# A change to a kernel

A Trainium2 kernel in raw Bass. Each change is traced through the code before it is run; then its result is given, and at the end why.

## The inputs

From the reference program:

~~~python
kernel_name = 'mk_xattn_seq_d1_seqx_r2_71ac46'
~~~

The reference program's inputs, by name, type and shape:

~~~text
x: float32 [16, 1024, 512]
ctx_1024: float32 [16, 64, 512]
mask_BxSxS2_ik1: int32 [16, 1024, 64]
L0_xattn_Wq: float32 [512, 1024]
L0_xattn_bq: float32 [1024]
L0_xattn_Wk: float32 [512, 1024]
L0_xattn_bk: float32 [1024]
L0_xattn_Wv: float32 [512, 1024]
L0_xattn_bv: float32 [1024]
L0_xattn_Wo: float32 [1024, 512]
L0_xattn_bo: float32 [512]
L0_xattn_gamma: float32 [512]
L0_xattn_beta: float32 [512]
~~~

## The kernel

This version passes the check below. Parts that the changes do not touch are left out, as marked.

~~~python
from contextlib import ExitStack
import concourse.bass as bass
from concourse import mybir
F32 = mybir.dt.float32
F16 = mybir.dt.float16
BF16 = mybir.dt.bfloat16
I32 = mybir.dt.int32
ALU = mybir.AluOpType
ACT = mybir.ActivationFunctionType
AX = mybir.AxisListType
P = 128
B, T, D = 16, 1024, 512
H, DK, NK = 16, 64, 64
HD = H * DK
HK = H * NK
DC = D // P
NP = HD // P
GB = 2
NG = B // GB
TT = 512
UB = T // TT
UNITS = GB * UB
NU = B * UB
TB = TT // P
KC = GB * NK
GT = NP * DC // 2
UT = NP * GB
QU = 4
FT = GT + UT
SBANKS, GBANKS, OBANKS, RBANKS = 2, 4, 4, 3
EARLY = NP // 2
W_SCALE, CTX_SCALE, X_SCALE = 64.0, 4.0, 4.0
K_SCALE, G_SCALE = 8.0, 16.0
V_SCALE, U_SCALE, P_SCALE = 32.0, 64.0, 1024.0
MASKED = -1.0e30
TINY, LN_EPS = 1e-15, 1e-5
COPIES = 3
def build(nc, xT, x, ctxT, maskT, wk, wqT, wv, wo, bk, bq, bv, bo, gamma, beta,
          sel_sum_d, sel_bc_d, part_d, out):
    scores_d = nc.dram_tensor("scores", (NU - UB, P, NP * TT), F32, kind="Internal").ap()
    u_d = nc.dram_tensor("u_halves", (B, P, NP * 2 * D), F16, kind="Internal").ap()
    with ExitStack() as ctx:
        def sb(name, shape, dt=F32, scope=ctx):
            return scope.enter_context(nc.sbuf_tensor(name, shape, dt))
        s32 = sb("s32", [P, 2, NP, TT])
        sel_sum, sel_bc = sb("sel_sum", [P, NP // 2, 32]), sb("sel_bc", [P, NP, 2, P], BF16)
        least = sb("least", [P, 1])
        score_max, key_max, neg_max = sb("score_max", [P, 1]), sb("key_max", [P, 1]), sb("neg_max", [P, 1])
        scores_phase(nc, xT, ctxT, maskT, wk, wqT, wv, wo, bk, bq, bv, sel_bc_d, scores_d, u_d,
                     s32, sel_bc, score_max, least)
        output_phase(nc, x, scores_d, u_d, bo, gamma, beta, sel_sum_d, part_d, out,
                     s32, sel_sum, sel_bc, score_max, least, key_max, neg_max)
def split_product(pe, out, lhs, rhs, first, last):
    (lhs_hi, lhs_lo), (rhs_hi, rhs_lo) = lhs, rhs
    pe.matmul(out, lhs_hi, rhs_hi, start=first, stop=False)
    pe.matmul(out, lhs_hi, rhs_lo, start=False, stop=False)
    return pe.matmul(out, lhs_lo, rhs_hi, start=False, stop=last)
def add_product(pe, out, lhs, rhs):
    (lhs_hi, lhs_lo), (rhs_hi, rhs_lo) = lhs, rhs
    pe.matmul(out, lhs_hi, rhs_hi, start=False, stop=False, skip_group_check=True)
    pe.matmul(out, lhs_hi, rhs_lo, start=False, stop=False, skip_group_check=True)
    return pe.matmul(out, lhs_lo, rhs_hi, start=False, stop=False, skip_group_check=True)
def project_heads(pe, banks, w_hi, w_lo, ctx_hi, ctx_lo, ready, pairs=range(NP)):
    for p in pairs:
        o = banks[p // 4][:, (p % 4) * KC:(p % 4 + 1) * KC]
        cols = slice(p * P, (p + 1) * P)
        for c in range(DC):
            mm = split_product(pe, o, (w_hi[:, c, cols], w_lo[:, c, cols]),
                               (ctx_hi[:, c, :], ctx_lo[:, c, :]), c == 0, c == DC - 1)
        if p % 4 == 3:
            mm.then_inc(ready, 1)
def rows_of(h):
    return slice(h * DK, (h + 1) * DK)
def of_head(kv, h, rows):
    return kv[rows_of(rows), :, :, h, :].rearrange("r p b k -> r (p b) k")
def projected(kv32, h):
    return kv32[rows_of(h), :, :].rearrange("r p (b k) -> r (p b) k", b=GB)
def split_heads(dve, kv_lo, kv_hi, kv32, scale, done):
    for h in range(2):
        dve.scalar_tensor_tensor(of_head(kv_lo, h, h), projected(kv32, h), scale, of_head(kv_hi, h, h),
                                 ALU.mult, ALU.subtract).then_inc(done, 1)
def fold_head_outputs(pe, bank, kv_hi, kv_lo, wo2, p, b):
    for k, half in enumerate((kv_hi, kv_lo)):
        for h in range(2):
            mm = pe.matmul(bank[rows_of(h), :], half[:, p, b, h, :], wo2[:, p, h, :],
                           start=(k == 0), stop=(k == 1), skip_group_check=True)
    return mm
def scores_phase(nc, xT, ctxT, maskT, wk, wqT, wv, wo, bk, bq, bv, sel_bc_d, scores_d, u_d,
                 s32, sel_bc, score_max, least):
    with ExitStack() as ctx:
        def sb(name, shape, dt=F32):
            return ctx.enter_context(nc.sbuf_tensor(name, shape, dt))
        def sem(name):
            return ctx.enter_context(nc.semaphore(name))
        def bank(name):
            return ctx.enter_context(nc.psum_tensor(name, [P, 512], F32))
# ... lines 97 to 134 left out
        def chunk(i):
            return weights[i // 4][i % 4]
        def weight_parts(i):
            c, w32_i = i % 4, staging(i)
            if i // 4 in (0, 2):
                hi, lo = (wk_hi, wk_lo) if i < 4 else (wv_hi, wv_lo)
                yield hi[:, c, :], lo[:, c, :], w32_i
            else:
                w2 = wq2 if i < 8 else wo2
                for h in range(2):
                    yield (*(w2[rows_of(rows), 2 * c:2 * c + 2, h, :] for rows in (h, 1 - h)),
                           w32_i[rows_of(h), :].rearrange("r (p d) -> r p d", p=2))
        def staging(i):
            if i < 8:
                return s32[:, i // 4, 2 * (i % 4):2 * (i % 4) + 2, :].rearrange("r p t -> r (p t)")
            return w32[:, i % 2, :]
        def w_loaded(i):
            return (w_in[i], 16) if i < 8 else (staged_in[i % 2], 16 * ((i - 8) // 2 + 1))
        split_behind = [{0: 8, 1: 9, 2: 10, 3: 11, 5: 12, 7: 13}, {1: 14, 3: 15}]
        quad_behind = [{}, {6: 0}, {1: 1, 4: 2, 7: 3}, {}]
        def u_tile(g, q, j):
            return g * FT + GT + QU * q + j, QU * q + j
        def u_half(q, j, half):
            return u_out[:, q % 2, j // 2, j % 2, half, :]
        block = ctx.enter_context(nc.Block())
        @block.sync
        def _(sp):
            def load_weight(i):
                if i >= 10:
                    sp.wait_ge(w_lo_done, i - 1)
                sp.dma_start(staging(i), chunk(i)).then_inc(w_loaded(i)[0], 16)
            def load_sel():
                sp.wait_ge(w_lo_done, 16)
                for i in range(2):
                    sp.dma_start(w32[:, i, :], sel_bc_d[i]).then_inc(w_loaded(16 + i)[0], 16)
            def load_ctx(g):
                sp.dma_start(ctx32[:, :, :], ctxT[:, :, bass.ds(g * KC, KC)].rearrange("c p k -> p c k"))\
                  .then_inc(ctx_in, 16)
            def load_x(n, b, u):
                sp.wait_ge(x_lo_done, n + 1)
                sp.dma_start(x32[:, u % 2, :, :],
                             xT[bass.ds(b, 1), :, :, (u % 2) * TT:(u % 2 + 1) * TT]
                             .rearrange("a c p t -> p (a c) t")).then_inc(x_in[u % 2], 16)
            def load_mask(b):
                sp.wait_ge(mask_ready, b + 1)
                for h in range(2):
                    sp.dma_start(mask32[h * NK:(h + 1) * NK, :],
                                 maskT[bass.ds(b, 1), :, :].rearrange("a k t -> (a k) t")).then_inc(mask_in, 16)
            def store_scores(n, u):
                sp.wait_ge(s_masked, (n + 2) * NP)
                sp.dma_start(scores_d[bass.ds(n, 1), :, :].rearrange("a p n -> p (a n)"),
                             s32[:, u % 2, :, :].rearrange("r p t -> r (p t)")).then_inc(s_stored[u % 2], 16)
            def store_u(g, q):
                for b in range(GB):
                    sp.wait_ge(f_lo_done, g * FT + GT + QU * q + 2 * (b + 1) + GBANKS)
                    sp.dma_start(u_d[bass.ds(g * GB + b, 1), :, 4 * q * D:4 * (q + 1) * D].rearrange("a p n -> p (a n)"),
                                 u_out[:, q % 2, b, :, :, :].rearrange("r p k d -> r (p k d)"))\
                      .then_inc(u_stored[q % 2], 16)
# ... lines 193 to 195 left out
            for half, w in enumerate((bk, bv)):
                sp.dma_start(bkv[:, half, :], w).then_inc(small_in, 16)
            sp.dma_start(bq32[:, :], bq).then_inc(small_in, 16)
            for i in range(8):
# ... lines 200 to 203 left out
            def group(g, first, last):
                if first:
                    load_weight(8)
                    load_weight(9)
                load_mask(g * GB + 1)
                if not last:
                    sp.wait_ge(ctx_lo_done, g + 1)
                    load_ctx(g + 1)
                for u in range(UNITS):
                    if not (last and u >= UNITS - 2):
                        load_x(g * UNITS + u + 2, g * GB + (u + 2) // UB, u)
                    if u == 2 and not last:
                        load_mask(g * GB + 2)
                    for i in {0: range(10, 14), 1: range(14, 16)}.get(u, ()) if first else ():
                        load_weight(i)
                    if first and u == 2:
                        load_sel()
                    if u == 1:
                        store_u(g, 0)
                    if u == 2:
                        store_u(g, 1)
                        store_u(g, 2)
                    if not (last and u >= UNITS - UB):
                        store_scores(g * UNITS + u, u)
                    if u == 2:
                        store_u(g, 3)
# ... lines 230 to 237 left out
        def _(pe):
            pe.sem_inc(s_summed, 2 * NP)
            def project_keys(g):
                pe.wait_ge(ctx_lo_done, g + 1)
                pe.wait_ge(kv32_done, 2 * g * NP)
                project_heads(pe, ps_k, wk_hi, wk_lo, ctx_hi, ctx_lo, kv_summed)
            def project_values(g, first):
                pe.wait_ge(c_ready, g + 1)
                if first:
                    pe.wait_ge(w_lo_done, 12)
                project_heads(pe, ps_k, wv_hi, wv_lo, ctx_hi, ctx_lo, kv_summed)
            def bias(g, pairs):
                for p in pairs:
                    for b in range(GB):
                        o = ps_k[0][:, 2 * (GB * p + b):2 * (GB * p + b) + 2]
                        for k, half in enumerate((kv_hi, kv_lo)):
                            mm = pe.matmul(o, half[:, p, b, :, :].rearrange("r h k -> r (h k)"), bq2[:, p, :],
                                           start=(k == 0), stop=(k == 1))
                if p == NP - 1:
                    mm.then_inc(c_summed, 1)
            def fold_q(g, p):
                if p == 0:
                    pe.wait_ge(kv_hi_done, 8 * g + 4)
                    pe.wait_ge(kv_lo_done, 4 * g + 2)
                for i in (2 * p, 2 * p + 1):
# ... lines 263 to 265 left out
                    for j in range(2):
                        cols = slice((2 * dp + j) * P, (2 * dp + j + 1) * P)
                        for h in range(2):
                            for k, half in enumerate((kv_hi, kv_lo)):
                                mm = pe.matmul(tile[:, j, :, h, :], wq2[:, p, h, cols], half[:, p, :, h, :],
                                               start=(k == 0), stop=(k == 1))
                    mm.then_inc(f_summed, 1)
            def fold_o(g, q, first):
                if q == 0:
                    pe.wait_ge(kv_hi_done, 8 * g + 8)
                    pe.wait_ge(kv_lo_done, 4 * g + 4)
                if first:
                    pe.wait_ge(w_lo_done, 13 + q)
                for j in range(QU):
                    i, f = u_tile(g, q, j)
                    pe.wait_ge(f_lo_done, i + 1)
                    fold_head_outputs(pe, ps_f[f % GBANKS], kv_hi, kv_lo, wo2, 2 * q + j % 2, j // 2)\
                        .then_inc(f_summed, 1)
            def scores(g, u, first):
                n, b = g * UNITS + u, u // UB
                pe.wait_ge(x_lo_done, n + 3)
                for p in range(NP):
                    if u == 0 and p < NP - EARLY:
                        fold_q(g, EARLY + p)
                    if u == 0:
                        pe.wait_ge(f_lo_done, g * FT + 2 * p + 2 + GBANKS)
                    pe.wait_ge(s_out, n * NP + p + 1)
                    for c in range(DC):
                        mm = split_product(pe, ps_s[p % SBANKS][:, :],
                                           (g_hi[:, p, c, b, :], g_lo[:, p, c, b, :]),
                                           (x_hi[:, u % 2, c, :], x_lo[:, u % 2, c, :]), c == 0, c == DC - 1)
                    mm.then_inc(s_summed, 1)
                    if p in quad_behind[u]:
                        fold_o(g, quad_behind[u][p], first)
            def group(g, first, last):
                for p in range(EARLY):
                    fold_q(g, p)
                    bias(g, (2 * p, 2 * p + 1))
                for u in range(UNITS):
                    scores(g, u, first)
                    if u == 0:
                        project_values(g, first)
                    if u == 2 and not last:
                        project_keys(g + 1)
# ... lines 310 to 319 left out
        def _(act):
            act.sem_inc(s_out, SBANKS)
            def split_weight(i):
                act.wait_ge(*w_loaded(i))
                for hi, _, w in weight_parts(i):
                    rounded = act.activation(hi, w, ACT.Copy, scale=W_SCALE)
                rounded.then_inc(w_hi_done, 1)
            def split_ctx(g):
                act.wait_ge(ctx_in, 16 * (g + 1))
                if not (isinstance(g, int) and g == 0):
                    act.wait_ge(kv_summed, 4 * g)
                act.activation(ctx_hi[:, :, :], ctx32[:, :, :], ACT.Copy, scale=CTX_SCALE).then_inc(ctx_hi_done, 1)
            def round_x(g, u):
                act.wait_ge(x_in[u % 2], g * (8 * UNITS) + 16 * (u // 2 + 1))
                act.wait_ge(s_summed, (g * UNITS + u + 1) * NP)
                act.activation(x_hi[:, u % 2, :, :], x32[:, u % 2, :, :], ACT.Copy, scale=X_SCALE)\
                   .then_inc(x_hi_done, 1)
            def kv_out(i, half):
                if not (isinstance(i, int) and i == 0):
                    act.wait_ge(kv_lo_done, 2 * i)
                for p in range(NP):
                    if p % 4 == 0:
                        act.wait_ge(kv_summed, 2 * i + p // 4 + 1)
                    act.activation(kv32[:, p, :], ps_k[p // 4][:, (p % 4) * KC:(p % 4 + 1) * KC], ACT.Identity,
                                   bias=bkv[:, half, p:p + 1], scale=1 / (W_SCALE * CTX_SCALE)).then_inc(kv32_done, 1)
            def round_kv(i, scale, other):
                if not other:
                    act.wait_ge(kv32_done, NP * (i + 1))
                for h in range(2):
                    rows = 1 - h if other else h
                    act.activation(of_head(kv_hi, h, rows), projected(kv32, h), ACT.Copy, scale=scale)\
                       .then_inc(kv_hi_done, 1)
            def round_g(g, p):
                if p == 0:
                    act.wait_ge(s_summed, (g * UNITS + 2) * NP)
                for i in (2 * p, 2 * p + 1):
                    dp = i % 2
                    act.wait_ge(f_summed, g * FT + i + 1)
                    act.activation(g_hi[:, p, 2 * dp:2 * dp + 2, :, :].rearrange("r c b k -> r (c b k)"),
                                   ps_f[i % GBANKS][:, :], ACT.Copy, scale=G_SCALE / (W_SCALE * K_SCALE))\
                       .then_inc(f_hi_done, 1)
            def round_u(g, q, first):
                if not (first and q < 2):
                    act.wait_ge(u_stored[q % 2], 32 * (2 * g + q // 2))
                for j in range(QU):
                    i, f = u_tile(g, q, j)
                    act.wait_ge(f_summed, i + 1)
                    act.activation(u_half(q, j, 0), ps_f[f % GBANKS][:, :], ACT.Copy,
                                   scale=U_SCALE / (W_SCALE * V_SCALE)).then_inc(f_hi_done, 1)
            def copy_sel(i):
                act.wait_ge(*w_loaded(16 + i))
                act.activation(sel_bc[:, 4 * i:4 * i + 4, :, :].rearrange("r p t k -> r (p t k)"),
                               w32[:, i, :], ACT.Copy)
            def scores_out(g, u, first, last):
# ... lines 374 to 384 left out
                for p in range(NP):
# ... lines 386 to 389 left out
                    act.activation(s32[:, u % 2, p, :], ps_s[p % SBANKS][:, :], ACT.Identity, bias=c_bias[:, k:k + 1],
                                   scale=1 / (G_SCALE * X_SCALE)).then_inc(s_out, 1)
                    if u == 1 and p < 2:
                        round_kv(2 * g + 1, V_SCALE, p == 1)
# ... lines 394 to 405 left out
            def group(g, first, last):
                for p in range(EARLY):
                    round_g(g, p)
                for u in range(UNITS):
                    scores_out(g, u, first, last)
# ... lines 411 to 426 left out
        def _(dve):
# ... lines 428 to 436 left out
            def split_weight(i):
                dve.wait_ge(w_hi_done, i + 1)
                for hi, lo, w in weight_parts(i):
                    split = dve.scalar_tensor_tensor(lo, w, W_SCALE, hi, ALU.mult, ALU.subtract)
                split.then_inc(w_lo_done, 1)
            def split_ctx(g):
                dve.wait_ge(ctx_hi_done, g + 1)
                dve.scalar_tensor_tensor(ctx_lo[:, :, :], ctx32[:, :, :], CTX_SCALE, ctx_hi[:, :, :],
                                         ALU.mult, ALU.subtract).then_inc(ctx_lo_done, 1)
            def split_x(g, u):
                dve.wait_ge(x_hi_done, g * UNITS + u + 1)
                dve.scalar_tensor_tensor(x_lo[:, u % 2, :, :], x32[:, u % 2, :, :], X_SCALE, x_hi[:, u % 2, :, :],
                                         ALU.mult, ALU.subtract).then_inc(x_lo_done, 1)
            def split_kv(i, scale):
                dve.wait_ge(kv_hi_done, 4 * i + 2)
                split_heads(dve, kv_lo, kv_hi, kv32, scale, kv_lo_done)
            def split_g(g, p):
                for i in (2 * p, 2 * p + 1):
                    dp = i % 2
                    at = lambda a: a[:, p, 2 * dp:2 * dp + 2, :, :].rearrange("r c b k -> r (c b k)")
                    dve.wait_ge(f_hi_done, g * FT + i + 1)
                    dve.scalar_tensor_tensor(at(g_lo), ps_f[i % GBANKS][:, :], G_SCALE / (W_SCALE * K_SCALE), at(g_hi),
                                             ALU.mult, ALU.subtract).then_inc(f_lo_done, 1)
            def split_u(g, q):
                for j in range(QU):
                    i, f = u_tile(g, q, j)
                    dve.wait_ge(f_hi_done, i + 1)
                    dve.scalar_tensor_tensor(u_half(q, j, 1), ps_f[f % GBANKS][:, :], U_SCALE / (W_SCALE * V_SCALE),
                                             u_half(q, j, 0), ALU.mult, ALU.subtract).then_inc(f_lo_done, 1)
            def bias(g):
                dve.wait_ge(c_summed, g + 1)
                dve.wait_ge(s_out, g * UNITS * NP + SBANKS)
                for h in range(2):
                    c = ps_k[0][rows_of(h), 0:2 * NP * GB].rearrange("r (n h) -> r n h", h=2)[:, :, h]
                    scaled = dve.tensor_scalar(c_bias[rows_of(h), :], c, 1 / (W_SCALE * K_SCALE), None, ALU.mult)
                scaled.then_inc(c_ready, 1)
            def mask(g, j):
                b = g * GB + j
                dve.wait_ge(mask_in, 32 * (b + 1))
                dve.tensor_scalar(mask_add[:, j % GB, :], mask32[:, :], -MASKED, MASKED, ALU.mult, ALU.add)\
                   .then_inc(mask_ready, 1)
                dve.wait_ge(mask_ready, b + 2)
                dve.tensor_reduce(mask_min[:, :], mask_add[:, j % GB, :], axis=AX.X, op=ALU.min).then_inc(least_steps, 1)
                dve.wait_ge(least_steps, 2 * b + 2)
                dve.tensor_tensor(least[:, :], least[:, :], mask_min[:, :], ALU.min).then_inc(least_steps, 1)
            def raise_max(k, p):
                dve.wait_ge(s_masked, k + NP)
                dve.wait_ge(max_steps, k + 2)
                dve.tensor_tensor(score_max[:, :], score_max[:, :], tile_max[:, (p + 1) % 2:(p + 1) % 2 + 1],
                                  ALU.max).then_inc(max_steps, 1)
            def mask_scores(g, u, first, last):
                n, j, t0 = g * UNITS + u, u // UB, (u % UB) * TT
                for p in range(NP):
                    if u == 0 and p < NP - EARLY:
                        split_g(g, EARLY + p)
                    dve.wait_ge(s_out, n * NP + p + 1 + SBANKS)
                    raise_max(n * NP + p, p)
                    dve.tensor_tensor_reduce(s32[:, u % 2, p, :], s32[:, u % 2, p, :], mask_add[:, j, t0:t0 + TT],
# ... lines 495 to 510 left out
            def group(g, first, last):
                for p in range(EARLY):
                    split_g(g, p)
                bias(g)
                for u in range(UNITS):
                    mask_scores(g, u, first, last)
            split_ctx(0)
            dve.wait_ge(bq_done, 2)
            for h in range(2):
                dve.scalar_tensor_tensor(bq2[rows_of(1 - h), :, h], bq32[rows_of(h), :], W_SCALE,
                                         bq2[rows_of(h), :, h], ALU.mult, ALU.subtract).then_inc(bq_done, 1)
            dve.wait_ge(zeroed, 1)
            for i in range(8):
# ... lines 524 to 526 left out
            mask(0, 0)
            group(0, True, False)
            with dve.Fori(1, NG - 1) as g:
                group(g, False, False)
            group(NG - 1, False, True)
            raise_max(NU * NP, NP)
def output_phase(nc, x, scores_d, u_d, bo, gamma, beta, sel_sum_d, part_d, out,
                 s32, sel_sum, sel_bc, score_max, least, key_max, neg_max):
    HT = TT // 2
    with ExitStack() as ctx:
        def sb(name, shape, dt=F32):
            return ctx.enter_context(nc.sbuf_tensor(name, shape, dt))
        def sem(name):
            return ctx.enter_context(nc.semaphore(name))
        def bank(name):
            return ctx.enter_context(nc.psum_tensor(name, [P, 512], F32))
        u2 = sb("u2", [P, 2, NP, 2, D], F16)
        p_hi, p_lo = sb("p_hi", [P, 2, NP, TT], F16), sb("p_lo", [P, 2, NP, TT], F16)
        y32 = sb("y32", [P, UNITS, TB, D])
        gamma_b, beta_b, bo_b = sb("gamma_b", [P, D]), sb("beta_b", [P, D]), sb("bo_b", [P, D])
        part = sb("part", [P, 2])
        den = sb("den", [P, HT])
        r_hi, r_mid, r_all = sb("r_hi", [P, HT], BF16), sb("r_mid", [P, HT], BF16), sb("r_all", [P, 2, HT], BF16)
        stats, mean_var = sb("stats", [P, TB, 6]), sb("mean_var", [P, TB, 2])
        var_eps, rstd, shift = sb("var_eps", [P, TB]), sb("rstd", [P, TB]), sb("shift", [P, TB])
        minus_half, ln_eps = sb("minus_half", [P, 1]), sb("ln_eps", [P, 1])
        ps_sum = bank("ps_sum")
        r32, rest = ps_sum[:, HT:2 * HT], ps_sum[:, 0:HT]
        ps_bc = [bank(f"ps_bc{i}") for i in range(RBANKS)]
        ps_o = [bank(f"ps_o{i}") for i in range(OBANKS)]
        sum_in, affine_in, consts_done = sem("sum_in"), sem("affine_in"), sem("consts_done")
        key_max_done, max_local, max_global, max_done = (sem(n) for n in (
            "key_max_done", "max_local", "max_global", "max_done"))
        s_in = [sem(f"s_in{i}") for i in range(2)]
        u_in = [sem(f"u_in{i}") for i in range(2)]
        x_in = [sem(f"xres_in{i}") for i in range(UNITS)]
        exp_done, e_summed = sem("exp_done"), sem("e_summed")
        den_done, r_done, r_hi_done = sem("den_done"), sem("r_done"), sem("r_hi_done")
        rest_done, r_mid_done, r_all_done = sem("rest_done"), sem("r_mid_done"), sem("r_all_done")
        r_spread, p_scaled = sem("r_spread"), sem("p_scaled")
        p_hi_done, p_lo_done = sem("p_hi_done"), sem("p_lo_done")
        o_written = sem("o_written")
        o_summed, y_added, mean_done = sem("o_summed"), sem("y_added"), sem("mean_done")
        eps_added, rstd_done, shift_done = sem("eps_added"), sem("rstd_done"), sem("shift_done")
        normed, scaled, shifted, bo_filled = sem("normed"), sem("scaled"), sem("shifted"), sem("bo_filled")
        y_stored = [sem(f"y_stored{i}") for i in range(UNITS)]
        spread_at = {(0, 2): 0, (0, 5): 1, (1, 0): 2, (1, 3): 3, (1, 6): 4, (2, 1): 5, (2, 4): 6, (2, 7): 7}
        sums_at = (1, 7)
        def tokens(a, b, u):
            t0 = (u % UB) * TT
            return a[bass.ds(b, 1), t0:t0 + TT, :].rearrange("a (n p) d -> p (a n) d", p=P)
        block = ctx.enter_context(nc.Block())
        @block.sync
        def _(sp):
            def load_scores(n, u):
                sp.wait_ge(p_scaled, (n - 1) * NP)
                sp.dma_start(s32[:, u % 2, :, :].rearrange("r p t -> r (p t)"),
                             scores_d[bass.ds(n - UB, 1), :, :].rearrange("a p n -> p (a n)"))\
                  .then_inc(s_in[u % 2], 16)
            def load_x(g, u):
                s = u % UNITS
                sp.wait_ge(y_stored[s], 16 * g + 16 * (u // UNITS) + 16)
                sp.dma_start(y32[:, s, :, :], tokens(x, g * GB + u // UB, u)).then_inc(x_in[s], 16)
            def load_u(half, place):
                sp.dma_start(u2[:, half, :, :, :].rearrange("r p k d -> r (p k d)"),
                             u_d[bass.ds(place, 1), :, :].rearrange("a p n -> p (a n)")).then_inc(u_in[half], 16)
            def store_y(g, u):
                sp.wait_ge(shifted, (g * UNITS + u + 1) * TB)
                sp.dma_start(tokens(out, g * GB + u // UB, u % UNITS), y32[:, u % UNITS, :, :])\
                  .then_inc(y_stored[u % UNITS], 16)
            for i in range(UNITS):
                sp.sem_inc(y_stored[i], 16)
            sp.dma_start(sel_sum[:, :, :], sel_sum_d).then_inc(sum_in, 16)
            sp.dma_start(part[:, :], part_d).then_inc(sum_in, 16)
            load_u(0, B - 1)
            for to, of in ((gamma_b, gamma), (beta_b, beta), (bo_b, bo)):
                sp.dma_start(to[:, :], of.rearrange("(a d) -> a d", a=1).to_broadcast([P, D])).then_inc(affine_in, 16)
            load_x(0, 0)
            load_x(0, 1)
            def group(g, first, last):
                for u in range(UNITS):
                    if not (last and u >= UNITS - 2):
                        load_scores(g * UNITS + u + 2, u)
                        load_x(g, u + 2)
                    if u % UB == 0 and not (last and u == UB):
                        if not (first and u == 0):
                            sp.wait_ge(o_summed, (g * UNITS + u) * TB + 2 * TB)
                        load_u(1 - u // UB, g * GB + u // UB)
                    if not (first and u == 0):
                        store_y(g, u - 1)
            group(0, True, False)
            with sp.Fori(1, NG - 1) as g:
                group(g, False, False)
            group(NG - 1, False, True)
            for t in range(TB):
                sp.wait_ge(shifted, NU * TB - TB + t + 1)
                sp.dma_start(tokens(out, B - 1, UNITS - 1)[:, t, :], y32[:, UNITS - 1, t, :])\
                  .then_inc(y_stored[UNITS - 1], 16)
            for i in range(UNITS - 1):
                sp.wait_ge(y_stored[i], 16 + 16 * NG)
            sp.wait_ge(y_stored[UNITS - 1], 16 + 16 * (NG - 1 + TB))
        @block.tensor
        def _(pe):
            pe.sem_inc(o_summed, 2 * TB)
            def sums(n, s):
                if not (isinstance(n, int) and n == 0):
                    pe.wait_ge(r_all_done, n)
                for i in range(4):
                    if i % 2 == 0:
                        pe.wait_ge(exp_done, 2 * n + i // 2 + 1)
                    for q in range(4):
                        th, p = q // 2, 4 * (q % 2) + i
                        mm = pe.matmul(ps_sum[32 * q:32 * q + 32, 0:HT], sel_sum[:, i, :],
                                       s32[:, s, p, th * HT:(th + 1) * HT],
                                       start=(i == 0), stop=(i == 3), skip_group_check=True)
                mm.then_inc(e_summed, 1)
            def spread(n, s, p):
                if p == 0:
                    pe.wait_ge(r_all_done, n + 1)
                pe.wait_ge(p_lo_done, n * NP + (p + 1 if p >= RBANKS else (2, 3, 1)[p]))
                for th in range(2):
                    mm = pe.matmul(ps_bc[p % RBANKS][:, th * HT:(th + 1) * HT], sel_bc[:, p, th, :], r_all[:, s, :],
                                   start=True, stop=True)
                mm.then_inc(r_spread, 1)
            def unit(g, u, last):
                n, s, b = g * UNITS + u, u % 2, u // UB
                more, more2 = not (last and u == UNITS - 1), not (last and u >= UNITS - 2)
                if u % UB == 0:
                    pe.wait_ge(u_in[b], 16 * g + 16)
                for t in range(TB):
                    pe.wait_ge(bo_filled, n * TB + t + 1)
                    for p in range(NP):
                        if more and (t, p) in spread_at:
                            spread(n + 1, 1 - s, spread_at[t, p])
                        if more2 and (t, p) == sums_at:
                            sums(n + 2, s)
                        if t == 0:
                            pe.wait_ge(p_lo_done, n * NP + p + 1 + RBANKS)
                        cols = slice(t * P, (t + 1) * P)
                        mm = add_product(pe, ps_o[t % OBANKS][:, :], (p_hi[:, s, p, cols], p_lo[:, s, p, cols]),
                                         (u2[:, b, p, 0, :], u2[:, b, p, 1, :]))
                    mm.then_inc(o_summed, 1)
            def group(g, last):
                for u in range(UNITS):
                    unit(g, u, last)
            for o in ps_o:
                mm = pe.matmul(o[:, :], sel_bc[:, 0, 0, :], sel_bc[:, 0:2, :, :].rearrange("r p t k -> r (p t k)"),
                               start=True, stop=True)
            mm.then_inc(o_written, 1)
            pe.wait_ge(sum_in, 32)
            sums(0, 0)
            for p in range(NP):
                spread(0, 0, p)
            sums(1, 1)
            with pe.Fori(0, NG - 1) as g:
                group(g, False)
            group(NG - 1, True)
        @block.scalar
        def _(act):
            def exps(n, u, half):
                if not isinstance(n, int) or n >= UB:
                    act.wait_ge(s_in[u % 2], 8 * n - 8 * (u % 2))
                e = s32[:, u % 2, :, :].rearrange("r (a b) t -> r a b t", a=2)[:, :, 2 * half:2 * half + 2, :]
                act.activation(e, e, ACT.Exp, bias=neg_max[:, 0:1]).then_inc(exp_done, 1)
            def r_first(n):
                act.wait_ge(r_done, n + 1)
                act.activation(r_hi[:, :], r32, ACT.Copy).then_inc(r_hi_done, 1)
            def r_second(n):
                act.wait_ge(rest_done, n + 1)
                act.activation(r_mid[:, :], rest, ACT.Copy).then_inc(r_mid_done, 1)
            def round_p(n, s, p):
                if p == 0:
                    act.wait_ge(o_summed, TB * n + TB)
                act.wait_ge(p_scaled, n * NP + p + 1)
                act.activation(p_hi[:, s, p, :], ps_bc[p % RBANKS][:, :], ACT.Copy).then_inc(p_hi_done, 1)
            def fill(n, t):
                act.wait_ge(y_added, n * TB + t + 1)
                act.activation(ps_o[t % OBANKS][:, :], bo_b[:, :], ACT.Copy, scale=P_SCALE * U_SCALE).then_inc(bo_filled, 1)
            def norm(g, u, t):
                act.wait_ge(shift_done, (g * UNITS + u) * TB + t + 1)
                y = y32[:, u, t, :]
                act.activation(y, y, ACT.Identity, bias=shift[:, t:t + 1], scale=rstd[:, t:t + 1]).then_inc(normed, 1)
            def group(g, last):
                for u in range(UNITS):
                    n, s = g * UNITS + u, (u + 1) % 2
                    more, more2 = not (last and u == UNITS - 1), not (last and u >= UNITS - 2)
                    halves = lambda *ps: [round_p(n + 1, s, p) for p in ps] if more else None
                    halves(0, 1)
                    if more2:
                        exps(n + 2, u, 0)
                    halves(2)
                    if more2:
                        exps(n + 2, u, 1)
                    halves(3)
                    if more:
                        fill(n + 1, 0)
                    norm(g, u, 0)
                    halves(4, 5)
                    if more2:
                        r_first(n + 2)
                    if more:
                        fill(n + 1, 1)
                    norm(g, u, 1)
                    halves(6)
                    if more2:
                        r_second(n + 2)
                    halves(7)
                    if more:
                        fill(n + 1, 2)
                    norm(g, u, 2)
                    if more:
                        fill(n + 1, 3)
                    norm(g, u, 3)
            act.wait_ge(max_done, 1)
            exps(0, 0, 0)
            exps(0, 0, 1)
            exps(1, 1, 0)
            exps(1, 1, 1)
            r_first(0)
            r_second(0)
            act.wait_ge(affine_in, 48)
            act.wait_ge(o_written, 1)
            for p in range(NP):
                round_p(0, 0, p)
                if p % 2 == 1:
                    fill(0, p // 2)
            r_first(1)
            r_second(1)
            with act.Fori(0, NG - 1) as g:
                group(g, False)
            group(NG - 1, True)
        @block.vector
        def _(dve):
            dve.sem_inc(p_lo_done, RBANKS)
            dve.sem_inc(y_added, OBANKS)
            def invert(n):
                dve.wait_ge(e_summed, n + 1)
                dve.tensor_scalar(den[:, :], ps_sum[:, 0:HT], TINY, None, ALU.add).then_inc(den_done, 1)
                dve.wait_ge(den_done, n + 1)
                dve.reciprocal(r32, den[:, :]).then_inc(r_done, 1)
            def second_part(n):
                dve.wait_ge(r_hi_done, n + 1)
                dve.scalar_tensor_tensor(rest, r_hi[:, :], part[:, 0:1], r32, ALU.mult, ALU.add)\
                   .then_inc(rest_done, 1)
            def third_part(n, s):
                dve.wait_ge(r_mid_done, n + 1)
                if not (isinstance(n, int) and n < 2):
                    dve.wait_ge(r_spread, (n - 1) * NP)
                dve.scalar_tensor_tensor(r_all[:, s, :], r_mid[:, :], part[:, 1:2], rest, ALU.mult, ALU.add)\
                   .then_inc(r_all_done, 1)
            def scale_p(n, s, p):
                dve.wait_ge(r_spread, n * NP + p + 1)
                spread = ps_bc[p % RBANKS][:, :]
                dve.tensor_tensor(spread, s32[:, s, p, :], spread, ALU.mult).then_inc(p_scaled, 1)
            def split_p(n, s, p):
                dve.wait_ge(p_hi_done, n * NP + p + 1)
                dve.tensor_tensor(p_lo[:, s, p, :], ps_bc[p % RBANKS][:, :], p_hi[:, s, p, :], ALU.subtract)\
                   .then_inc(p_lo_done, 1)
            def residual(g, u, t):
                n = g * UNITS + u
                k = n * TB + t
                if t == 0:
                    dve.wait_ge(x_in[u], 16 * g + 16)
                dve.wait_ge(o_summed, k + 1 + 2 * TB)
                y = y32[:, u, t, :]
                dve.scalar_tensor_tensor(y, ps_o[t % OBANKS][:, :], 1 / (P_SCALE * U_SCALE), y, ALU.mult, ALU.add)\
                   .then_inc(y_added, 1)
                dve.wait_ge(y_added, k + 1 + OBANKS)
                dve.bn_stats(stats[:, t, :], y)
                dve.drain()
                dve.bn_aggr(mean_var[:, t, :], stats[:, t, :]).then_inc(mean_done, 1)
            def shift_of(g, u, t):
                k = (g * UNITS + u) * TB + t + 1
                dve.wait_ge(rstd_done, k)
                dve.tensor_scalar(shift[:, t:t + 1], mean_var[:, t, 0:1], rstd[:, t:t + 1], -1.0, ALU.mult, ALU.mult)\
                   .then_inc(shift_done, 1)
            def group(g, last):
                for u in range(UNITS):
                    n, s = g * UNITS + u + 1, (u + 1) % 2
                    more, more2 = not (last and u == UNITS - 1), not (last and u >= UNITS - 2)
                    scale = lambda p: scale_p(n, s, p) if more else None
                    split = lambda p: split_p(n, s, p) if more else None
                    scale(0)
                    scale(1)
                    split(0)
                    scale(2)
                    split(1)
                    residual(g, u, 0)
                    scale(3)
                    split(2)
                    shift_of(g, u, 0)
                    scale(4)
                    split(3)
                    if more2:
                        invert(n + 1)
                    residual(g, u, 1)
                    scale(5)
                    split(4)
                    shift_of(g, u, 1)
                    scale(6)
                    split(5)
                    if more2:
                        second_part(n + 1)
                    scale(7)
                    split(6)
                    residual(g, u, 2)
                    if more2:
                        third_part(n + 1, 1 - s)
                    split(7)
                    shift_of(g, u, 2)
                    residual(g, u, 3)
                    shift_of(g, u, 3)
            dve.tensor_scalar(key_max[:, :], least[:, :], -1.0, MASKED, ALU.mult, ALU.add).then_inc(key_max_done, 1)
            dve.wait_ge(key_max_done, 1)
            dve.tensor_tensor(score_max[:, :], score_max[:, :], key_max[:, :], ALU.max).then_inc(max_local, 1)
            dve.wait_ge(max_global, 1)
            dve.tensor_scalar(neg_max[:, :], key_max[:, :], -1.0, None, ALU.mult).then_inc(max_done, 1)
            dve.wait_ge(sum_in, 32)
            invert(0)
            second_part(0)
            third_part(0, 0)
            for p in range(NP):
                scale_p(0, 0, p)
                if p > 0:
                    split_p(0, 0, p - 1)
            split_p(0, 0, NP - 1)
            invert(1)
            second_part(1)
            third_part(1, 1)
            with dve.Fori(0, NG - 1) as g:
                group(g, False)
            group(NG - 1, True)
        @block.gpsimd
        def _(pool):
            pool.wait_ge(max_local, 1)
            pool.partition_all_reduce(key_max[:, :], score_max[:, :], P, bass.bass_isa.ReduceOp.max)\
                .then_inc(max_global, 1)
            pool.memset(minus_half[:, :], -0.5).then_inc(consts_done, 1)
            pool.memset(ln_eps[:, :], LN_EPS).then_inc(consts_done, 1)
            pool.wait_ge(consts_done, 2)
            pool.wait_ge(affine_in, 48)
            def inv_std(g, u, t):
                k = (g * UNITS + u) * TB + t + 1
                pool.wait_ge(mean_done, k)
                pool.tensor_tensor(var_eps[:, t:t + 1], mean_var[:, t, 1:2], ln_eps[:, :], ALU.add)\
                    .then_inc(eps_added, 1)
                pool.wait_ge(eps_added, k)
                pool.tensor_tensor(rstd[:, t:t + 1], var_eps[:, t:t + 1], minus_half[:, :], ALU.pow)\
                    .then_inc(rstd_done, 1)
            def affine(g, u, t):
                k = (g * UNITS + u) * TB + t + 1
                y = y32[:, u, t, :]
                pool.wait_ge(normed, k)
                pool.tensor_tensor(y, y, gamma_b[:, :], ALU.mult).then_inc(scaled, 1)
                pool.wait_ge(scaled, k)
                pool.tensor_tensor(y, y, beta_b[:, :], ALU.add).then_inc(shifted, 1)
            def group(g):
                for u in range(UNITS):
                    for t in range(TB):
                        inv_std(g, u, t)
                        affine(g, u, t)
            with pool.Fori(0, NG) as g:
                group(g)
def kernel(**inputs):
# ... lines 891 to 894 left out
    def columns(v):
        return v.reshape(-1, P).T
    sel_sum = np.zeros((P, NP // 2, 32), np.float32)
    sel_bc = np.zeros((P, NP, 2, P), np.float32)
# ... lines 899 to 925 left out
    for name, v in arrays.items():
        arrays[name] = v = np.ascontiguousarray(v)
        aps[name] = nc.dram_tensor(name + "_in", v.shape, mybir.dt.from_np(v.dtype), kind="ExternalInput").ap()
    out = nc.dram_tensor("out", (B, T, D), F32, kind="ExternalOutput").ap()
# ... lines 930 to 934 left out
~~~

## The check

Each version is built for the chip and then run in the instruction-level simulator with its race detector on. The run must end, and the outputs must be finite and agree with the reference within bounds. A version can fail by a data race, a semaphore race, a deadlock, NaN or inf, wrong values, a read of memory that it has not written, or a refusal by the build. The simulator fills memory that was never written with NaN and refuses most reads of bytes that still belong to an earlier tile. The race detector takes semaphore waits and drains, with what follows from them, as order. Queue order serves between TensorE's matmuls and transposes, except in the row-tile case below; on another engine it does not order a compute instruction's write after an earlier compute instruction's read, whatever the distance. It also counts as data races, when nothing orders them, two engines on one PSUM bank and 32-partition quadrant, reads included; two matmuls from different row tiles of one tiling mode into one bank and quadrant; and two Pool instructions in which different Q7 cores both read or both write the same 16 partitions, the cores being counted from each operand's start partition. A wait on an engine's compute instruction covers its earlier compute instructions. Most reads of SBUF or PSUM bytes last written under another tensor's name are refused, padding included.

## Change 1, to the kernel above

~~~diff
--- before.py
+++ after.py
@@ -27,7 +27,7 @@
 UT = NP * GB
 QU = 4
 FT = GT + UT
-SBANKS, GBANKS, OBANKS, RBANKS = 2, 4, 4, 3
+SBANKS, GBANKS, OBANKS, RBANKS = 2, 4, 3, 4
 EARLY = NP // 2
 W_SCALE, CTX_SCALE, X_SCALE = 64.0, 4.0, 4.0
 K_SCALE, G_SCALE = 8.0, 16.0
@@ -563,15 +563,21 @@
         exp_done, e_summed = sem("exp_done"), sem("e_summed")
         den_done, r_done, r_hi_done = sem("den_done"), sem("r_done"), sem("r_hi_done")
         rest_done, r_mid_done, r_all_done = sem("rest_done"), sem("r_mid_done"), sem("r_all_done")
-        r_spread, p_scaled = sem("r_spread"), sem("p_scaled")
+        r_halves, r_spread, p_scaled = sem("r_halves"), sem("r_spread"), sem("p_scaled")
         p_hi_done, p_lo_done = sem("p_hi_done"), sem("p_lo_done")
         o_written = sem("o_written")
         o_summed, y_added, mean_done = sem("o_summed"), sem("y_added"), sem("mean_done")
         eps_added, rstd_done, shift_done = sem("eps_added"), sem("rstd_done"), sem("shift_done")
         normed, scaled, shifted, bo_filled = sem("normed"), sem("scaled"), sem("shifted"), sem("bo_filled")
         y_stored = [sem(f"y_stored{i}") for i in range(UNITS)]
-        spread_at = {(0, 2): 0, (0, 5): 1, (1, 0): 2, (1, 3): 3, (1, 6): 4, (2, 1): 5, (2, 4): 6, (2, 7): 7}
-        sums_at = (1, 7)
+        spread_at = {(0, 2): 0, (2, 0): 1}
+        sums_at = (1, 5)
+        order = (0, 1, 4, 5, 2, 3, 6, 7)
+        def o_bank(u, t):
+            k = u * TB + t
+            return ps_o[1 if k == UNITS * TB - 1 else k % OBANKS]
+        def o_since(u, t):
+            return {0: 4, 1: 2, 2: 4, UNITS * TB - 1: 2}.get((u * TB + t) % (UNITS * TB), OBANKS)
         def tokens(a, b, u):
             t0 = (u % UB) * TT
             return a[bass.ds(b, 1), t0:t0 + TT, :].rearrange("a (n p) d -> p (a n) d", p=P)
@@ -640,14 +646,21 @@
                                        s32[:, s, p, th * HT:(th + 1) * HT],
                                        start=(i == 0), stop=(i == 3), skip_group_check=True)
                 mm.then_inc(e_summed, 1)
-            def spread(n, s, p):
-                if p == 0:
+            def spread(n, s, half):
+                if half == 0:
                     pe.wait_ge(r_all_done, n + 1)
-                pe.wait_ge(p_lo_done, n * NP + (p + 1 if p >= RBANKS else (2, 3, 1)[p]))
-                for th in range(2):
-                    mm = pe.matmul(ps_bc[p % RBANKS][:, th * HT:(th + 1) * HT], sel_bc[:, p, th, :], r_all[:, s, :],
-                                   start=True, stop=True)
-                mm.then_inc(r_spread, 1)
+                pe.wait_ge(p_lo_done, n * NP + half * RBANKS + RBANKS)
+                for k in range(2):
+                    if k == 1:
+                        pe.wait_ge(r_halves, 2 * n + half + 1)
+                    for j in range(RBANKS):
+                        p, th = order[half * RBANKS + j], (j + k) % 2
+                        q = 2 * th + p // 4
+                        mm = pe.matmul(ps_bc[j][:, th * HT:(th + 1) * HT], sel_bc[32 * q:32 * q + 32, p, th, :],
+                                       r_all[32 * q:32 * q + 32, s, :], start=True, stop=True, skip_group_check=True)
+                    if k == 0:
+                        mm.then_inc(r_halves, 1)
+                mm.then_inc(r_spread, RBANKS)
             def unit(g, u, last):
                 n, s, b = g * UNITS + u, u % 2, u // UB
                 more, more2 = not (last and u == UNITS - 1), not (last and u >= UNITS - 2)
@@ -655,15 +668,15 @@
                     pe.wait_ge(u_in[b], 16 * g + 16)
                 for t in range(TB):
                     pe.wait_ge(bo_filled, n * TB + t + 1)
-                    for p in range(NP):
-                        if more and (t, p) in spread_at:
-                            spread(n + 1, 1 - s, spread_at[t, p])
-                        if more2 and (t, p) == sums_at:
+                    for i, p in enumerate(order):
+                        if more2 and (t, i) == sums_at:
                             sums(n + 2, s)
+                        if more and (t, i) in spread_at:
+                            spread(n + 1, 1 - s, spread_at[t, i])
                         if t == 0:
-                            pe.wait_ge(p_lo_done, n * NP + p + 1 + RBANKS)
+                            pe.wait_ge(p_lo_done, n * NP + i + 1 + RBANKS)
                         cols = slice(t * P, (t + 1) * P)
-                        mm = add_product(pe, ps_o[t % OBANKS][:, :], (p_hi[:, s, p, cols], p_lo[:, s, p, cols]),
+                        mm = add_product(pe, o_bank(u, t)[:, :], (p_hi[:, s, p, cols], p_lo[:, s, p, cols]),
                                          (u2[:, b, p, 0, :], u2[:, b, p, 1, :]))
                     mm.then_inc(o_summed, 1)
             def group(g, last):
@@ -675,8 +688,8 @@
             mm.then_inc(o_written, 1)
             pe.wait_ge(sum_in, 32)
             sums(0, 0)
-            for p in range(NP):
-                spread(0, 0, p)
+            for half in range(2):
+                spread(0, 0, half)
             sums(1, 1)
             with pe.Fori(0, NG - 1) as g:
                 group(g, False)
@@ -694,14 +707,14 @@
             def r_second(n):
                 act.wait_ge(rest_done, n + 1)
                 act.activation(r_mid[:, :], rest, ACT.Copy).then_inc(r_mid_done, 1)
-            def round_p(n, s, p):
-                if p == 0:
+            def round_p(n, s, i):
+                if i == 0:
                     act.wait_ge(o_summed, TB * n + TB)
-                act.wait_ge(p_scaled, n * NP + p + 1)
-                act.activation(p_hi[:, s, p, :], ps_bc[p % RBANKS][:, :], ACT.Copy).then_inc(p_hi_done, 1)
-            def fill(n, t):
-                act.wait_ge(y_added, n * TB + t + 1)
-                act.activation(ps_o[t % OBANKS][:, :], bo_b[:, :], ACT.Copy, scale=P_SCALE * U_SCALE).then_inc(bo_filled, 1)
+                act.wait_ge(p_scaled, n * NP + i + 1)
+                act.activation(p_hi[:, s, order[i], :], ps_bc[i % RBANKS][:, :], ACT.Copy).then_inc(p_hi_done, 1)
+            def fill(n, u, t):
+                act.wait_ge(y_added, n * TB + t + 1 + TB - o_since(u % UNITS, t))
+                act.activation(o_bank(u % UNITS, t)[:, :], bo_b[:, :], ACT.Copy, scale=P_SCALE * U_SCALE).then_inc(bo_filled, 1)
             def norm(g, u, t):
                 act.wait_ge(shift_done, (g * UNITS + u) * TB + t + 1)
                 y = y32[:, u, t, :]
@@ -719,23 +732,23 @@
                         exps(n + 2, u, 1)
                     halves(3)
                     if more:
-                        fill(n + 1, 0)
+                        fill(n + 1, u + 1, 0)
                     norm(g, u, 0)
                     halves(4, 5)
                     if more2:
                         r_first(n + 2)
                     if more:
-                        fill(n + 1, 1)
+                        fill(n + 1, u + 1, 1)
                     norm(g, u, 1)
                     halves(6)
                     if more2:
                         r_second(n + 2)
                     halves(7)
                     if more:
-                        fill(n + 1, 2)
+                        fill(n + 1, u + 1, 2)
                     norm(g, u, 2)
                     if more:
-                        fill(n + 1, 3)
+                        fill(n + 1, u + 1, 3)
                     norm(g, u, 3)
             act.wait_ge(max_done, 1)
             exps(0, 0, 0)
@@ -749,7 +762,7 @@
             for p in range(NP):
                 round_p(0, 0, p)
                 if p % 2 == 1:
-                    fill(0, p // 2)
+                    fill(0, 0, p // 2)
             r_first(1)
             r_second(1)
             with act.Fori(0, NG - 1) as g:
@@ -758,7 +771,7 @@
         @block.vector
         def _(dve):
             dve.sem_inc(p_lo_done, RBANKS)
-            dve.sem_inc(y_added, OBANKS)
+            dve.sem_inc(y_added, TB)
             def invert(n):
                 dve.wait_ge(e_summed, n + 1)
                 dve.tensor_scalar(den[:, :], ps_sum[:, 0:HT], TINY, None, ALU.add).then_inc(den_done, 1)
@@ -774,13 +787,14 @@
                     dve.wait_ge(r_spread, (n - 1) * NP)
                 dve.scalar_tensor_tensor(r_all[:, s, :], r_mid[:, :], part[:, 1:2], rest, ALU.mult, ALU.add)\
                    .then_inc(r_all_done, 1)
-            def scale_p(n, s, p):
-                dve.wait_ge(r_spread, n * NP + p + 1)
-                spread = ps_bc[p % RBANKS][:, :]
-                dve.tensor_tensor(spread, s32[:, s, p, :], spread, ALU.mult).then_inc(p_scaled, 1)
-            def split_p(n, s, p):
-                dve.wait_ge(p_hi_done, n * NP + p + 1)
-                dve.tensor_tensor(p_lo[:, s, p, :], ps_bc[p % RBANKS][:, :], p_hi[:, s, p, :], ALU.subtract)\
+            def scale_p(n, s, i):
+                dve.wait_ge(r_spread, n * NP + i + 1)
+                spread = ps_bc[i % RBANKS][:, :]
+                dve.tensor_tensor(spread, s32[:, s, order[i], :], spread, ALU.mult).then_inc(p_scaled, 1)
+            def split_p(n, s, i):
+                dve.wait_ge(p_hi_done, n * NP + i + 1)
+                p = order[i]
+                dve.tensor_tensor(p_lo[:, s, p, :], ps_bc[i % RBANKS][:, :], p_hi[:, s, p, :], ALU.subtract)\
                    .then_inc(p_lo_done, 1)
             def residual(g, u, t):
                 n = g * UNITS + u
@@ -789,9 +803,9 @@
                     dve.wait_ge(x_in[u], 16 * g + 16)
                 dve.wait_ge(o_summed, k + 1 + 2 * TB)
                 y = y32[:, u, t, :]
-                dve.scalar_tensor_tensor(y, ps_o[t % OBANKS][:, :], 1 / (P_SCALE * U_SCALE), y, ALU.mult, ALU.add)\
+                dve.scalar_tensor_tensor(y, o_bank(u, t)[:, :], 1 / (P_SCALE * U_SCALE), y, ALU.mult, ALU.add)\
                    .then_inc(y_added, 1)
-                dve.wait_ge(y_added, k + 1 + OBANKS)
+                dve.wait_ge(y_added, k + 1 + TB)
                 dve.bn_stats(stats[:, t, :], y)
                 dve.drain()
                 dve.bn_aggr(mean_var[:, t, :], stats[:, t, :]).then_inc(mean_done, 1)
@@ -811,28 +825,28 @@
                     split(0)
                     scale(2)
                     split(1)
-                    residual(g, u, 0)
                     scale(3)
                     split(2)
+                    residual(g, u, 0)
+                    split(3)
                     shift_of(g, u, 0)
-                    scale(4)
-                    split(3)
                     if more2:
                         invert(n + 1)
+                    scale(4)
+                    scale(5)
                     residual(g, u, 1)
-                    scale(5)
                     split(4)
-                    shift_of(g, u, 1)
+                    if more2:
+                        second_part(n + 1)
                     scale(6)
                     split(5)
-                    if more2:
-                        second_part(n + 1)
                     scale(7)
                     split(6)
-                    residual(g, u, 2)
+                    shift_of(g, u, 1)
                     if more2:
                         third_part(n + 1, 1 - s)
                     split(7)
+                    residual(g, u, 2)
                     shift_of(g, u, 2)
                     residual(g, u, 3)
                     shift_of(g, u, 3)
~~~

### Trace

**Step 1. The hunks, in order.**
- Constants: `OBANKS` 4→3, `RBANKS` 3→4. This sizes `ps_o` and `ps_bc` and the `p_lo_done` seed.
- Semaphores and tables: new `r_halves`, `spread_at` with two entries, `sums_at = (1, 5)`, `order`, `o_bank`, `o_since`.
- PE `spread`: works per half, on four banks of `ps_bc`. It uses 32-row slices of `sel_bc` and `r_all`, waits on `p_lo_done` and `r_halves`, and adds 4 to `r_spread`.
- PE `unit`: p walks `order`; the output bank comes from `o_bank(u, t)`.
- PE preamble: `for half in range(2): spread(0, 0, half)`.
- ACT `round_p`, `fill`: `round_p` is indexed by position i. `fill` uses `o_bank` and a new `y_added` threshold.
- ACT group: `fill(n + 1, u + 1, t)`. ACT preamble: `fill(0, 0, p // 2)`.
- DVE: `y_added` is seeded with `TB`. `scale_p` and `split_p` are indexed by i, and `residual` uses `o_bank`.
- DVE group: scales, splits, residuals and inversion parts are reordered. The DVE preamble is in no hunk.

**Step 2. PSUM space.** `ps_sum` takes 1 bank, `ps_bc` 4 and `ps_o` 3. That is 8 banks of 2 KiB, which is exactly the 16 KiB per partition. It fits.

**Step 3. Bank rotation of `ps_o`.** For k = 0..15 the banks are 0,1,2,0,1,2,0,1,2,0,1,2,0,1,2 and then 1.
- In the next group, k=0 uses bank 0, last used at k=12, distance 4.
- k=1 uses bank 1, last used at k=15, distance 2.
- k=2 uses bank 2, last used at k=14, distance 4.
- k=15 follows k=13, distance 2. All others have distance 3.

`o_since` gives the same numbers. `residual` K leaves `y_added` at 4+K+1, and the fill for K waits for K+1+4−since, which is the residual of K−since. The reuse itself is guarded. Passing `u + 1` = 4 is reduced by `u % UNITS`.

**Step 4. Are the row tiles in `spread` kept apart?** Half 0 has p = 0,1,4,5.
- At k=0, th = 0,1,0,1, so q = 0,2,1,3 on banks 0,1,2,3. Each bank gets one row tile.
- At k=1, th = 1,0,1,0, so q = 2,0,3,1 on the same banks. Different row tiles now reach each bank.

The Trainium skill's PSUM page says different row tiles must not write one bank at once, and that software has to synchronise them. Here `pe.wait_ge(r_halves, 2 * n + half + 1)` stands between the passes, with one increment per half. For n=0, half=0 it waits for 1, given by the last k=0 matmul. The wait covers the earlier ones. No conflict arises.

The slices start at 0, 32, 64 and 96, equal for both operands, and each output is 256 fp32 columns. In `sums`, group q holds th = q//2 and the heads of p//4 = q%2, so q = 2·th + p//4 names the right rows. The fill of `sel_bc` in `kernel` is left out and is not judged.

**Step 5. `spread` against the release of its banks.** `p_lo_done` is seeded with 4. Half 0 of n=0 waits for 0+0+4 = 4, which the seed meets. Half 1 of n=0 waits for 0+4+4 = 8, so it needs `split_p` for i = 0,1,2,3. That is the right hazard guard, since half 1 writes all four banks again.

**Step 6. Can the DVE preamble reach `split_p(0, 0, 3)`?** The unchanged loop is `for p in range(NP): scale_p(0, 0, p)` with `if p > 0: split_p(0, 0, p - 1)`. The queue order is therefore scale 0, scale 1, split 0, scale 2, split 1, scale 3, split 2, scale 4, split 3.

The values by hand:
- PE half 0 ends with `mm.then_inc(r_spread, RBANKS)`, so `r_spread` = 4.
- scale 0..3 wait for 1..4 and pass. `p_scaled` reaches 4.
- ACT `round_p` 0..3 waits for `p_scaled` 1..4 and passes. `round_p` 0 also needs `o_summed` ≥ 4, and PE seeded 8. Between them, `fill(0, 0, 0)` waits for 0+0+1+4−4 = 1 and `fill(0, 0, 1)` for 2+4−2 = 4. The seed of 4 in `y_added` meets both, and `p_hi_done` reaches 4.
- split 0, 1, 2 pass, so `p_lo_done` = 4+3 = 7.
- scale 4 waits for `r_spread` ≥ 5. The value is 4.
- PE is in `spread(0, 0, 1)`, waiting for `p_lo_done` ≥ 8. The value is 7.

The missing increment belongs to split 3, which sits behind scale 4 on the DVE queue. Scale 4 needs the increment that half 1 gives only at its end. `p_lo_done` has no other incrementer than its seed and `split_p`, and `r_spread` none but `spread`. The two engines wait on each other for ever.

**Step 7. Does the group loop share the cycle?** In the new group, `split(3)` comes after `residual(g, u, 0)` and before `scale(4)`, so that order was adapted. `residual(0, 0, 0)` needs `o_summed` ≥ 9, and PE runs t=0 of the unit before `(2, 0)`. Only the prologue keeps the old interleaving, and it runs first.

**Step 8. Is the ACT preamble sound by itself?** `fill(0, 0, 3)` has k=3, `o_since` = 3, and a threshold of 3+1+4−3 = 5. The seed gives 4, so it needs `residual(0, 0, 0)`. In the DVE program that residual follows `second_part(1)`, which waits for `r_hi_done` ≥ 2. The second increment is `r_first(1)`, which ACT issues after `fill(0, 0, 3)`. This is a second closed cycle, independent of the first and met later.

**Step 9. Anything earlier?** The scores phase uses `SBANKS` and `GBANKS`, which keep their values. Its left-out parts are outside the diff. Before the stall, `ps_bc` passes PE → DVE by `r_spread`, DVE → ACT by `p_scaled` and ACT → DVE by `p_hi_done`. `ps_o` is first written by the `o_written` matmuls, on which ACT waits before its fills. `sel_bc[:, 0:2, :, :]` gives 512 columns, one bank. No unordered access appears before the stall.

**Step 10. Weighing.** Two cycles exist in the output prologue, and both are certain on every schedule, since they rest on semaphore counts and queue order alone. The first met is scale 4 against `spread(0, 0, 1)`, with `r_spread` at 4 and `p_lo_done` at 7. The second is `fill(0, 0, 3)` against `r_first(1)`. The forecast is that the run stops with PE and DVE waiting, before any output row is stored.

Verdict before the run: it deadlocks (chance of passing: 2 in 100).

### Result

The version deadlocked.

~~~text
DeadlockException: Deadlock detected!
simulate(): machine quiescent with 45 timeline(s) still parked — deadlock:
  core 0 I-5074: parked on SemWait { wait: SyncWait { sync_type: semaphore, id: 167, ant_name: Some("p_scaled"), wait_mode: sem_ge_imm, wait_value: Some(8), wait_reg: None }, receive_overhead_ns: 0 }
  core 0 I-5298: parked on SemWait { wait: SyncWait { sync_type: semaphore, id: 169, ant_name: Some("p_lo_done"), wait_mode: sem_ge_imm, wait_value: Some(8), wait_reg: None }, receive_overhead_ns: 29 }
  core 0 I-6659: parked on SemWait { wait: SyncWait { sync_type: semaphore, id: 167, ant_name: Some("p_scaled"), wait_mode: sem_ge_imm, wait_value: Some(5), wait_reg: None }, receive_overhead_ns: 8 }
[cut]
~~~

## Trying a fix

Steps 6 and 8 hold. `p_lo_done` 8 is `spread(0, 0, 1)`; `p_scaled` 5 is `round_p(0, 0, 4)`; `p_scaled` 8 is `load_scores(2, 0)`. `scale_p(0, 0, 4)` lies in the cut part. The ACT group repeats the slip: fills 1 and 3 and `norm` 1 precede rounds that their producers need.

~~~diff
--- before.py
+++ after.py
@@ -732,4 +732,5 @@
                         exps(n + 2, u, 1)
                     halves(3)
+                    fill(n, u, 3)
                     if more:
                         fill(n + 1, u + 1, 0)
@@ -738,16 +739,14 @@
                     if more2:
                         r_first(n + 2)
-                    if more:
-                        fill(n + 1, u + 1, 1)
-                    norm(g, u, 1)
                     halves(6)
                     if more2:
                         r_second(n + 2)
                     halves(7)
+                    norm(g, u, 1)
+                    if more:
+                        fill(n + 1, u + 1, 1)
+                    norm(g, u, 2)
                     if more:
                         fill(n + 1, u + 1, 2)
-                    norm(g, u, 2)
-                    if more:
-                        fill(n + 1, u + 1, 3)
                     norm(g, u, 3)
             act.wait_ge(max_done, 1)
@@ -762,5 +761,5 @@
             for p in range(NP):
                 round_p(0, 0, p)
-                if p % 2 == 1:
+                if p % 2 == 1 and p < NP - 1:
                     fill(0, 0, p // 2)
             r_first(1)
@@ -860,9 +859,9 @@
             second_part(0)
             third_part(0, 0)
-            for p in range(NP):
-                scale_p(0, 0, p)
-                if p > 0:
-                    split_p(0, 0, p - 1)
-            split_p(0, 0, NP - 1)
+            for half in range(2):
+                for j in range(RBANKS):
+                    scale_p(0, 0, half * RBANKS + j)
+                for j in range(RBANKS):
+                    split_p(0, 0, half * RBANKS + j)
             invert(1)
             second_part(1)
~~~

Splits 0 to 3 now raise `p_lo_done` to 8 before scale 4. Fill 3 follows round 3 of its own unit, when residual 0 or, for k=15, residual 1 can finish. `norm` 1 and fills 1 and 2 follow round 7, so residuals 2 and 3 can run. Fill order and counts stay, the last unit included. The row-tiled `spread`, never run past its first half, and the left-out filling of `sel_bc` remain the risk. Chance of passing: 84 in 100.

The patched version passed the check.

The run confirms the patched counts and order together, not each move alone, and not on a chip. The patch cures the fault and keeps the 3/4 bank split and row-tiled `spread`. It gives up the DVE prologue's interleaving and the early issue of `norm` 1 and of fills 1, 2 and 3. "Fill 3 follows round 3 of its own unit" is false: `fill(n, u, 3)` follows `round_p(n + 1, s, 3)`. No other place to mend shows.

## Why change 1 failed

The rule comes from the code: an in-order queue cannot reach an increment that stands behind a wait depending on it. The kernel before the change spread one pair of heads at a time. Pair 3 waited for 4, a seed of 3 plus split 0, which DVE issued before scale 3.

With three output banks the same rule binds `fill`. A fill must stand behind the rounds that the residual freeing its bank needs. Four banks let fill 3 wait for the previous unit's residual 3; now it waits for residual 0 or 1 of its own unit.

A chip would hang too by the same counts (not run); the Trainium skill's hang page lists unsatisfiable waits as a cause.

The trace in hindsight. The forecast was right. Step 6 decided it.

Step 7 is false where it says "Only the prologue keeps the old interleaving". The ACT group keeps its old order too, and it closes cycles with the new DVE order and bank rotation. `fill(n + 1, u + 1, 1)` at u=0 waits for residual 2, which DVE issues after split 7, while `halves(6)` and `halves(7)` sit behind that fill. Likewise `norm(g, u, 1)` waits for `shift_of(g, u, 1)`, placed behind split 6. And `fill(n + 1, u + 1, 3)` at u=0 waits for the next unit's residual 0, whose rounds come later on the ACT queue.

Step 10's "Two cycles exist in the output prologue" holds. It says nothing of the group's cycles, which would be met later.

Step 8's second fault is real by count (5 against 4). The patched version lacks it: `p < NP - 1` leaves fills 0 to 2 in the prologue, and `fill(n, u, 3)` in the group supplies the fourth. None of these later cycles was reached in the failing run.

To carry over. When a per-item handshake becomes a per-batch one, or a bank rotation gets shorter, list each in-order queue's prologue as well as its loop, and check that every increment on that queue which the next batch or bank reuse needs, directly or through another queue, stands before the queue's first wait on that batch or reuse.
